# A change to a kernel

A Trainium2 kernel in raw Bass for eight cores. Each change is traced through the code before it is run; then its result is given, and at the end why.

## The inputs

From the reference program:

~~~python
kernel_name = 'mk_seq_postln_d1_jaxref_2048_d12554'
def setup_inputs(seed: int = 0):
    np.random.seed(seed)
    _w = jnp.asarray
    def _L0_attn_setup():
        import jax, jax.numpy as jnp
        import numpy as np
        B, S, H = (4, 2048, 2048)
        key = jax.random.key(seed)
        k1, k2, k3 = jax.random.split(key, 3)
        xav_qkv = float(np.sqrt(6.0 / (H + 3 * H)))
        xav_out = float(np.sqrt(6.0 / (H + H)))
        return {'hidden_states': jax.random.normal(k1, (B, S, H), dtype=jnp.float32), 'w_qkv': jax.random.uniform(k2, (3 * H, H), minval=-xav_qkv, maxval=xav_qkv, dtype=jnp.float32), 'b_qkv': jnp.zeros((3 * H,), dtype=jnp.float32), 'w_out': jax.random.uniform(k3, (H, H), minval=-xav_out, maxval=xav_out, dtype=jnp.float32), 'b_out': jnp.zeros((H,), dtype=jnp.float32)}
    _L0_attn_in = _L0_attn_setup()
    def _L0_ffn_setup():
        import jax, jax.numpy as jnp
        import numpy as np
        BLOCK = 64
        def dequant4bit(q, scale):
            return (q.astype(jnp.float32) - 7.5) * jnp.repeat(scale, BLOCK, axis=1)
        key = jax.random.key(seed)
        ks = jax.random.split(key, 11)
        B, S, D, H, R = (4, 2048, 2048, 8192, 16)
        return {'x1': jax.random.normal(ks[0], (B, S, D), jnp.float32), 'w_up_q': jax.random.randint(ks[1], (H, D), 0, 16, dtype=jnp.int32), 'w_up_scale': jax.random.uniform(ks[2], (H, D // BLOCK), jnp.float32) * 0.02, 'b_up': jax.random.normal(ks[3], (H,), jnp.float32) * 0.01, 'w_up_lora_a': jax.random.normal(ks[4], (D, R), jnp.float32) * 0.02, 'w_up_lora_b': jax.random.normal(ks[5], (R, H), jnp.float32) * 0.02, 'w_down_q': jax.random.randint(ks[6], (D, H), 0, 16, dtype=jnp.int32), 'w_down_scale': jax.random.uniform(ks[7], (D, H // BLOCK), jnp.float32) * 0.02, 'b_down': jax.random.normal(ks[8], (D,), jnp.float32) * 0.01, 'w_down_lora_a': jax.random.normal(ks[9], (H, R), jnp.float32) * 0.02, 'w_down_lora_b': jax.random.normal(ks[10], (R, D), jnp.float32) * 0.02}
    _L0_ffn_in = _L0_ffn_setup()
    _d = {
        "L0_attn_hidden_states": _L0_attn_in["hidden_states"],
        "L0_attn_w_qkv": _L0_attn_in["w_qkv"],
        "L0_attn_b_qkv": _L0_attn_in["b_qkv"],
        "L0_attn_w_out": _L0_attn_in["w_out"],
        "L0_attn_b_out": _L0_attn_in["b_out"],
        "L0_ffn_w_up_q": _L0_ffn_in["w_up_q"],
        "L0_ffn_w_up_scale": _L0_ffn_in["w_up_scale"],
        "L0_ffn_b_up": _L0_ffn_in["b_up"],
        "L0_ffn_w_up_lora_a": _L0_ffn_in["w_up_lora_a"],
        "L0_ffn_w_up_lora_b": _L0_ffn_in["w_up_lora_b"],
        "L0_ffn_w_down_q": _L0_ffn_in["w_down_q"],
        "L0_ffn_w_down_scale": _L0_ffn_in["w_down_scale"],
        "L0_ffn_b_down": _L0_ffn_in["b_down"],
        "L0_ffn_w_down_lora_a": _L0_ffn_in["w_down_lora_a"],
        "L0_ffn_w_down_lora_b": _L0_ffn_in["w_down_lora_b"],
    }
    _x0 = _d["L0_attn_hidden_states"]
    _d["L0_attn_hidden_states"] = jax.random.normal(jax.random.fold_in(jax.random.key(seed), 1), (4, 2048, 2048), dtype=_x0.dtype)
    del _x0
    return _d
~~~

## The kernel

This version passes the check below. Parts that the changes do not touch are left out, as marked.

~~~python
import contextlib
import numpy as np
import concourse.bass as bass
import concourse.mybir as mybir
from concourse.bass_utils import run_bass_kernel_spmd
F32 = mybir.dt.float32
BF16 = mybir.dt.bfloat16
I8 = mybir.dt.int8
AF = mybir.ActivationFunctionType
ALU = mybir.AluOpType
AX = mybir.AxisListType
EPS = 1e-5
D = 2048
T = 2048
TO = 1024
FF = 8192
R = 16
DC = D // 128
NCH = 40
RING = 7
NU = 64
NUNIT = 4 * NU
NW = 4
NQ = 3
NL = 16
LAST = NUNIT - NL
def unit_at(p):
    base = LAST - 3 * NL
    if p < base:
        return p
    g, r = divmod(p - base, 4)
    return base + 3 * g + r if r < 3 else LAST + g
PLACE = {unit_at(p): p for p in range(NUNIT)}
def build_program():
    nc = bass.Bass("TRN2", target_bir_lowering=False)
    RSQH = float(1.0 / np.sqrt(D))
    def din(name, shape, dtype=F32):
        return nc.dram_tensor(name, shape, dtype, kind="ExternalInput")
    xq = din("xq", [128, DC * TO])
    xo = din("xo", [128, DC * TO])
    xn = din("xn", [8, 128, 4096])
    xres = din("xres", [TO, D])
    wq0 = din("wq0", [128, DC * 512])
    wq1 = din("wq1", [6, 128, 4096])
    wk = din("wk", [8, 128, 4096])
    wv = din("wv", [8, 128, 4096])
    wo = din("wo", [8, 128, 4096])
    bq = din("bq", [128, DC])
    bk = din("bk", [128, DC])
    bv = din("bv", [128, DC])
    bo = din("bo", [D])
    ident = din("ident", [128, 128])
    upq = din("upq", [NU, 128, 2048], I8)
# ... lines 54 to 62 left out
    y = nc.dram_tensor("y", [TO, D], F32, kind="ExternalOutput")
    LIMIT = 212800
    ARENA = nc.bump_sbuf(LIMIT)[0]
    SIZE = {F32: 4, BF16: 2, I8: 1}
    top = [0]
    def sb(name, n, dtype, at=None):
        start = top[0] if at is None else at
        end = start + (n * SIZE[dtype] + 31) // 32 * 32
        if at is None:
            top[0] = end
        assert end <= LIMIT, f"{name} overflows sbuf ({end})"
        return nc.alloc_sbuf_tensor_at(name, [128, n], dtype, offset=ARENA + start)
    s_bq, s_bv = sb("s_bq", DC, F32), sb("s_bv", DC, F32)
# ... lines 76 to 98 left out
    KB = 1024
    R1 = top[0]
    R2, R3, R4 = R1 + 32 * KB, R1 + 64 * KB, R1 + 96 * KB
    CH = R1 + 128 * KB
    PW = CH + RING * 8 * KB
    s_xq = sb("s_xq", DC * TO, BF16, R1)
    s_xo = sb("s_xo", DC * TO, BF16, R2)
    s_qt = sb("s_qt", DC * TO, BF16, R3)
    s_qk = sb("s_qk", DC * TO, BF16, R4)
    s_pt = sb("s_pt", DC * TO, BF16, R3)
    s_px = sb("s_px", DC * TO, BF16, R4)
    s_ctx = sb("s_ctx", DC * TO, BF16, R1)
    s_ch = [sb(f"s_ch{i}", 4096, BF16, CH + i * 8 * KB) for i in range(RING)]
    s_p = [sb(f"s_p{i}", T, BF16, PW + i * 4 * KB) for i in range(2)]
    s_h = [sb(f"s_h{i}", D, F32, R2 + i * 8 * KB) for i in range(8)]
    s_bo = sb("s_bo", D, F32, PW)
# ... lines 115 to 120 left out
    s_w = [sb(f"s_w{i}", 2048, BF16, CH + 40 * KB + i * 4 * KB) for i in range(NW)]
    s_l = [sb(f"s_l{i}", 2048, BF16, (R4 if i < 8 else R2) + i % 8 * 4 * KB) for i in range(NL)]
    s_q = [sb(f"s_q{i}", 2048, I8, CH + i * 2 * KB) for i in range(NQ)]
    s_su = [sb(f"s_su{i}", 256, F32, CH + 6 * KB + i * KB) for i in range(2)]
    def cols(b, n):
        return b[:, :].rearrange("p (c o) -> p c o", o=n)
    xq_v, xo_v, qt_v, qk_v = (cols(b, TO) for b in (s_xq, s_xo, s_qt, s_qk))
    pt_v, px_v, ctx_v, xt_v = (cols(b, TO) for b in (s_pt, s_px, s_ctx, s_xt))
    ch512 = [cols(b, 512) for b in s_ch]
    ch256 = [cols(b, 256) for b in s_ch]
    wu_v = [cols(b, 128) for b in s_w]
    wd_v = [cols(b, 512) for b in s_w]
    ld_v = [cols(b, 512) for b in s_l]
    qu_v = [cols(b, 128) for b in s_q]
    qd_v = [cols(b, 512) for b in s_q]
    aup_v, adn_v = cols(s_aup, R), cols(s_adn, R)
    xq_d, xo_d = (t[:, :].rearrange("p (c t) -> p c t", t=TO) for t in (xq, xo))
    wq0_d = wq0[:, :].rearrange("p (c o) -> p c o", o=512)
    def x2(u):
        return (s_x2a if u < 32 else s_x2b)[:, (u % 32) * 512:(u % 32) * 512 + 512]
    with contextlib.ExitStack() as stack:
        en = stack.enter_context
        ps = en(nc.psum_tensor("ps", [128, 4096], F32))
        def bank(b):
            return ps[:, b * 512:(b + 1) * 512]
        def bank16(b):
            return ps[:, b * 512:(b + 1) * 512].bitcast(BF16).rearrange("p (c t) -> p c t", t=128)
        def S(name):
            return en(nc.semaphore(name))
        def SS(name, n):
            return [S(f"{name}{i}") for i in range(n)]
        d_c, d_cc, d_z = S("d_c"), S("d_cc"), S("d_z")
        d_x0, d_w0 = SS("d_x0_", 8), SS("d_w0_", 8)
        d_xo, d_ch, d_xr = S("d_xo"), SS("d_ch", RING), SS("d_xr", 8)
        d_bo, d_bd, d_sd = S("d_bo"), S("d_bd"), S("d_sd")
        d_q, d_su = SS("d_q", NQ), SS("d_su", 2)
        d_ya, d_yb = S("d_ya"), S("d_yb")
        pe_t0, pe_t1 = S("pe_t0"), S("pe_t1")
        pe_r, pe_s, pe_tr = S("pe_r"), S("pe_s"), S("pe_tr")
        pe_o, pe_x = S("pe_o"), S("pe_x")
        pe_l1, pe_l2, pe_u, pe_w, pe_d = S("pe_l1"), S("pe_l2"), S("pe_u"), S("pe_w"), S("pe_d")
        ac_t, ac_tr, ac_exp, ac_std, ac_x = S("ac_t"), S("ac_tr"), S("ac_exp"), S("ac_std"), S("ac_x")
        ac_xb, ac_h = S("ac_xb"), S("ac_h")
        ac_l1, ac_l2, ac_u, ac_y = S("ac_l1"), S("ac_l2"), S("ac_u"), S("ac_y")
        dv_i, dv_t, dv_r, dv_m4, dv_m, dv_mr, dv_nb = (S(n) for n in ("dv_i", "dv_t", "dv_r", "dv_m4", "dv_m", "dv_mr", "dv_nb"))
        dv_rs, dv_n, dv_tr, dv_h, dv_bn, dv_mv, dv_rstd = (S(n) for n in ("dv_rs", "dv_n", "dv_tr", "dv_h", "dv_bn", "dv_mv", "dv_rstd"))
        dv_x, dv_q, dv_d, dv_nmr, dv_y = (S(n) for n in ("dv_x", "dv_q", "dv_d", "dv_nmr", "dv_y"))
        po_b, po_d = S("po_b"), S("po_d")
        def pair(g):
            return g % 4 if g < 32 else (1, 0, 3, 2)[g % 4]
        def key_blocks(qt):
            return (0, 1, 2, 3) if qt < 2 else (2, 3, 0, 1)
        def up_bank(hf, u):
            return (4 * ((u // 4) % 2) + u % 4 + 4 * hf) % 8
        def dn_bank(hf, db, t):
            return (4 * ((db + 1) % 2) + t + 4 * hf) % 8
        def prog_pool(g):
            def chunk(k):
                if k >= RING:
                    if k - RING < 32:
                        g.wait_ge(pe_t1, max(4, 2 * (k - RING) + 2))
                    else:
                        g.wait_ge(pe_o, 8 * ((k - RING - 32) // 2 + 1))
                src = wq1[k - 2] if k < 8 else (wk, xn, wv, wo)[k // 8 - 1][k % 8]
                g.dma_start(s_ch[k % RING][:, :], src).then_inc(d_ch[k % RING], 16)
            for i in range(8):
                g.dma_start(xq_v[:, 2 * i:2 * i + 2, :], xq_d[:, 2 * i:2 * i + 2, :]).then_inc(d_x0[i], 16)
                g.dma_start(ch512[i // 4][:, 2 * (i % 4):2 * (i % 4) + 2, :], wq0_d[:, 2 * i:2 * i + 2, :]).then_inc(d_w0[i], 16)
            chunk(2)
            chunk(3)
            g.dma_start(s_id[:, :], ident[:, :]).then_inc(d_cc, 16)
            g.dma_start(s_bk[:, :], bk[:, :]).then_inc(d_cc, 16)
            g.dma_start(s_aup[:, :], aup[:, :]).then_inc(d_cc, 16)
            g.dma_start(s_adn[:, :], adn[:, :]).then_inc(d_cc, 16)
            for k in range(4, 7):
                chunk(k)
            g.wait_ge(dv_i, 3)
            for j in range(4):
                g.dma_start(s_bupl[32 * j:32 * j + R, :], bupl[j]).then_inc(d_z, 16)
                g.dma_start(s_bdnl[32 * j:32 * j + R, :], bdnl[:, :]).then_inc(d_z, 16)
            for k in range(7, 15):
                chunk(k)
                for c in (2 * (k - 7), 2 * (k - 7) + 1):
                    g.dma_start(xo_v[:, c, :], xo_d[:, c, :]).then_inc(d_xo, 16)
            for k in range(15, 27):
                chunk(k)
            for t in range(8):
                if t == 4:
                    for k in range(27, 34):
                        chunk(k)
                g.wait_ge(d_xr[t], 16)
                g.wait_ge(d_bo, 16)
                g.tensor_tensor(s_h[t][:, :], s_h[t][:, :], s_bo[:, :], ALU.add).then_inc(po_b, 1)
            for k in range(34, NCH):
                chunk(k)
            g.wait_ge(d_bd, 16)
            for t in range(8):
                g.wait_ge(ac_h, t + 1)
                g.tensor_tensor(s_h[t][:, :], s_h[t][:, :], s_bdn[:, :], ALU.add).then_inc(po_d, 1)
        def prog_sync(s):
            s.dma_start(s_bq[:, :], bq[:, :]).then_inc(d_c, 16)
            s.dma_start(s_bv[:, :], bv[:, :]).then_inc(d_c, 16)
            s.dma_start(s_bup[:, :], bup[:, :]).then_inc(d_c, 16)
            s.wait_ge(pe_s, 32)
# ... lines 225 to 227 left out
            s.dma_start(s_bo[:, :], bo[:].partition_broadcast(128)).then_inc(d_bo, 16)
            s.wait_ge(pe_t0, 48)
            s.wait_ge(pe_t1, 48)
            for t in range(4, 8):
                s.dma_start(s_h[t][:, :], xres[t * 128:(t + 1) * 128, :]).then_inc(d_xr[t], 16)
# ... lines 233 to 235 left out
            for p in range(NUNIT):
# ... lines 237 to 243 left out
                if p >= NQ:
                    s.wait_ge(dv_q, p - NQ + 1)
                s.dma_start(s_q[p % NQ][:, :], upq[i] if i < NU else dnq[i - NU]).then_inc(d_q[p % NQ], 16)
                if p == 48:
                    s.wait_ge(po_d, 8)
# ... lines 249 to 253 left out
            s.wait_ge(d_yb, 16 * 8)
        def prog_pe(t):
            def chunk_ready(k):
                t.wait_ge(d_ch[k % RING], 16 * ((k - 2) // RING + 1 if k % RING < 2 else k // RING + 1))
            def mm(b, w, x, first, last):
                return t.matmul(bank(b), w, x, start=first, stop=last)
            for c in range(DC):
                if c % 2 == 0:
                    t.wait_ge(d_x0[c // 2], 16)
                    t.wait_ge(d_w0[c // 2], 16)
                for o in range(4):
                    for qb in range(2):
                        m = mm(2 * o + qb, ch512[c // 8][:, c % 8, o * 128:(o + 1) * 128],
                               xq_v[:, c, qb * 512:qb * 512 + 512], c == 0, c == DC - 1)
                        if c == DC - 1:
                            m.then_inc(pe_t1 if qb else pe_t0, 1)
            def tile(G, k, half, source, ready=None):
                b = 2 * pair(G)
                chunk_ready(k)
                t.wait_ge(ac_t, G - 3)
                t.wait_ge(dv_t, G - 3)
                for c in range(DC):
                    if ready is not None:
                        t.wait_ge(ac_t, ready + c + 1)
                        t.wait_ge(dv_t, ready + c + 1)
                    for qb in range(2):
                        m = mm(b + qb, ch256[k % RING][:, c, half * 128:half * 128 + 128],
                               source[:, c, qb * 512:qb * 512 + 512], c == 0, c == DC - 1)
                        if c == DC - 1:
                            m.then_inc(pe_t1 if qb else pe_t0, 1)
            for G in range(4, 16):
                tile(G, G // 2, G % 2, xq_v)
            for G in range(16, 32):
                tile(G, G // 2, G % 2, qt_v, 0 if G == 16 else None)
            t.wait_ge(ac_t, 31)
            t.wait_ge(d_cc, 16 * 4)
            for qt in range(8):
                for c in range(DC):
                    m = t.matmul(ps[:, 4 * 512 + qt:4 * 512 + qt + 1], qt_v[:, c, qt * 128:(qt + 1) * 128],
                                 s_bk[:, c:c + 1], start=(c == 0), stop=(c == DC - 1))
            m.then_inc(pe_r, 1)
            def transposes(qt):
                t.wait_ge(dv_n, qt + 1)
                for hb in range(2):
                    for i in range(8):
                        kc = 8 * hb + i
                        m = t.transpose(bank16(4 * (qt % 2) + hb)[:, i, :], s_p[qt % 2][:, kc * 128:(kc + 1) * 128], s_id[:, :])
                    m.then_inc(pe_tr, 1)
            t.wait_ge(d_xo, 16 * DC)
            for qt in range(8):
                if qt == 0:
                    t.wait_ge(ac_t, 32)
                    t.wait_ge(dv_t, 32)
                elif qt == 1:
                    t.wait_ge(dv_r, 1)
                else:
                    t.wait_ge(ac_exp, qt - 1)
                for i, kb in enumerate(key_blocks(qt)):
                    if qt >= 2 and i == 2:
                        t.wait_ge(ac_tr, qt - 1)
                        t.wait_ge(dv_tr, qt - 1)
                    for c in range(DC):
# ... lines 316 to 318 left out
                if qt:
                    transposes(qt - 1)
            def px(G, qb):
                k = G // 2
                chunk_ready(k)
                t.wait_ge(ac_tr, 4 * qb + 4)
                t.wait_ge(dv_tr, 4 * qb + 4)
                for c in range(DC):
                    m = mm(2 * pair(G) + qb, ch256[k % RING][:, c, (G % 2) * 128:(G % 2) * 128 + 128],
                           pt_v[:, c, qb * 512:qb * 512 + 512], c == 0, c == DC - 1)
                m.then_inc(pe_t1 if qb else pe_t0, 1)
            t.wait_ge(ac_exp, 7)
            px(32, 0)
            t.wait_ge(ac_tr, 7)
            t.wait_ge(dv_tr, 7)
            px(33, 0)
            transposes(7)
            px(32, 1)
            px(33, 1)
            t.wait_ge(ac_exp, 8)
            t.wait_ge(ac_tr, 8)
            t.wait_ge(dv_tr, 8)
            for G in range(34, 48):
# ... lines 342 to 344 left out
            def norm_transposes(i):
                t.wait_ge(ac_xb, i + 1)
                if i >= 2:
                    t.wait_ge(ac_x, i - 1)
                    t.wait_ge(dv_x, i - 1)
                for hb in range(2):
                    for j in range(8):
                        c = 8 * hb + j
                        m = t.transpose(bank16(4 + 2 * (i % 2) + hb)[:, j, :], s_xb[i % 2][:, c * 128:(c + 1) * 128], s_id[:, :])
                    m.then_inc(pe_x, 1)
            for sl in range(4):
                for i in range(8):
                    h = 8 * sl + i
                    if h < 2:
                        t.wait_ge(dv_t if h else ac_t, 62)
                    elif h == 4:
                        t.wait_ge(dv_t, 64)
                    if h >= 4:
                        t.wait_ge(dv_h, h - 3)
                    for c in range(DC):
                        if i == 0 and c % 8 == 0:
                            chunk_ready(32 + 2 * sl + c // 8)
                        if h == 0:
                            t.wait_ge(ac_t, 48 + c + 1)
                        m = mm(h % 4, ctx_v[:, c, i * 128:(i + 1) * 128], ch512[(32 + 2 * sl + c // 8) % RING][:, c % 8, :],
                               c == 0, c == DC - 1)
                    m.then_inc(pe_o, 1)
                    if sl == 3 and i >= 2:
                        norm_transposes(i - 2)
            t.wait_ge(d_z, 16 * 8)
            for hf in range(2):
                h0 = hf * 512
                t.wait_ge(ac_x, 4 * (hf + 1))
                t.wait_ge(dv_x, 4 * (hf + 1))
                t.wait_ge(dv_h, 32)
# ... lines 380 to 385 left out
                for u in range(NU):
# ... lines 387 to 390 left out
                    if u == 4:
                        if hf:
                            t.wait_ge(dv_d, 16)
                        else:
                            t.wait_ge(ac_x, 8)
                            t.wait_ge(dv_x, 8)
                    if u >= 8:
# ... lines 398 to 431 left out
            for i in range(4):
                for u in range(NU):
                    if i == 0 and u % 4 == 0:
                        t.wait_ge(dv_q, PLACE[LAST + u // 4] + 1)
                    mm(dn_bank(1, 3, i), x2(u)[:, i * 128:(i + 1) * 128], ld_v[u // 4][:, u % 4, :], u == 0, False)
                mm(dn_bank(1, 3, i), s_t2[:, i * 128:(i + 1) * 128], s_bdnl[:, 3 * 512:4 * 512], False, True).then_inc(pe_d, 1)
        def prog_act(a):
            def std(i):
                a.wait_ge(dv_mv, i + 1)
                a.activation(s_std[:, i:i + 1], s_mv[:, 2 * i + 1:2 * i + 2], AF.Sqrt, bias=s_eps[:, 0:1]).then_inc(ac_std, 1)
            def normed(i):
                a.wait_ge(dv_nmr, i + 1)
                if i >= 2:
                    a.wait_ge(pe_x, 2 * (i - 1))
                a.activation(s_xb[i % 2][:, :], s_h[i][:, :], AF.Identity, scale=s_rstd[:, i:i + 1],
                             bias=s_nmr[:, i:i + 1]).then_inc(ac_xb, 1)
            def norm_transposed(i):
                a.wait_ge(pe_x, 2 * i + 1)
                a.activation(xt_v[:, 0:8, i * 128:(i + 1) * 128], bank16(4 + 2 * (i % 2)), AF.Copy).then_inc(ac_x, 1)
            def residual(i):
                a.activation(s_h[i][:, :], s_h[i][:, :], AF.Identity, scale=s_rstd[:, i:i + 1],
                             bias=s_nmr[:, i:i + 1]).then_inc(ac_h, 1)
            def store(i, c0, done):
                a.wait_ge(dv_nmr, 9 + i)
                a.activation(s_h[i][:, c0:D], s_h[i][:, c0:D], AF.Identity, scale=s_rstd[:, 8 + i:9 + i],
                             bias=s_nmr[:, 8 + i:9 + i]).then_inc(ac_y, 1)
                a.wait_ge(ac_y, i + 1)
                a.dma_start(y[i * 128:(i + 1) * 128, c0:D], s_h[i][:, c0:D]).then_inc(done, 16)
            a.wait_ge(d_c, 16 * 3)
            a.wait_ge(dv_i, 3)
            for G in range(32):
                a.wait_ge(pe_t0, G + 1)
                if G < 16:
                    a.activation(qt_v[:, G, 0:512], bank(2 * pair(G)), AF.Identity, bias=s_bq[:, G:G + 1]).then_inc(ac_t, 1)
                else:
                    a.activation(qk_v[:, G - 16, 0:512], bank(2 * pair(G)), AF.Copy).then_inc(ac_t, 1)
            def transposed(qt):
                a.wait_ge(pe_tr, 2 * qt + 1)
                a.activation(pt_v[:, 0:8, qt * 128:(qt + 1) * 128], bank16(4 * (qt % 2)), AF.Copy).then_inc(ac_tr, 1)
            for qt in range(8):
                a.wait_ge(dv_nb, qt + 1)
                if qt >= 2:
                    a.wait_ge(pe_tr, 2 * (qt - 1))
                b = 4 * (qt % 2) * 512
                a.activation(s_p[qt % 2][:, :], ps[:, b:b + 2048], AF.Exp, bias=s_nb[:, qt:qt + 1], scale=RSQH,
                             accum_out=s_sum[:, qt:qt + 1]).then_inc(ac_exp, 1)
                if qt:
                    transposed(qt - 1)
            a.wait_ge(pe_t0, 33)
            a.activation(px_v[:, 0, 0:512], bank(2 * pair(32)), AF.Copy).then_inc(ac_t, 1)
            a.wait_ge(pe_t0, 34)
            a.activation(px_v[:, 1, 0:512], bank(2 * pair(33)), AF.Copy).then_inc(ac_t, 1)
            transposed(7)
            for G in range(34, 64):
                a.wait_ge(pe_t0, G + 1)
                if G < 48:
                    a.activation(px_v[:, G - 32, 0:512], bank(2 * pair(G)), AF.Copy).then_inc(ac_t, 1)
                else:
                    a.activation(ctx_v[:, G - 48, 0:512], bank(2 * pair(G)), AF.Identity, bias=s_bv[:, G - 48:G - 47]).then_inc(ac_t, 1)
            for i in range(8):
                std(i)
                normed(i)
                if i >= 2:
                    norm_transposed(i - 2)
            for hf in range(2):
                b1, b2 = (3 + 4 * hf) % 8, 4 * hf
                a.wait_ge(pe_l1, hf + 1)
                for j in range(4):
                    a.activation(s_t1[32 * j:32 * j + R, :], bank(b1)[0:R, :], AF.Copy).then_inc(ac_l1, 1)
                if hf == 0:
                    norm_transposed(6)
                    norm_transposed(7)
                for u in range(NU):
                    a.wait_ge(pe_u, hf * NU + u + 1)
                    a.activation(x2(u), bank(up_bank(hf, u)), AF.Relu, bias=s_bup[:, u:u + 1]).then_inc(ac_u, 1)
                    if hf == 0 and u % 4 == 3 and 3 < u < 36:
                        residual(u // 4 - 1)
# ... lines 509 to 515 left out
                for j in range(4):
                    a.activation(s_t2[32 * j:32 * j + R, :], bank(b2)[32 * j:32 * j + R, :], AF.Copy).then_inc(ac_l2, 1)
            for i in range(4, 8):
                std(8 + i)
                store(i, 1024, d_yb)
        def prog_dve(v):
            def transposed(qt):
                v.wait_ge(pe_tr, 2 * qt + 2)
                v.tensor_copy(pt_v[:, 8:16, qt * 128:(qt + 1) * 128], bank16(4 * (qt % 2) + 1)).then_inc(dv_tr, 1)
# ... lines 525 to 546 left out
            def stats(k, i, blk):
                v.bn_stats(s_bn[:, (i * 4 + blk) * 6:(i * 4 + blk) * 6 + 6], s_h[i][:, blk * 512:(blk + 1) * 512]).then_inc(dv_bn, 1)
            def moments(k, i):
                v.bn_aggr(s_mv[:, 2 * k:2 * k + 2], s_bn[:, i * 24:(i + 1) * 24]).then_inc(dv_mv, 1)
            def rstd(k):
                v.wait_ge(ac_std, k + 1)
                v.reciprocal(s_rstd[:, k:k + 1], s_std[:, k:k + 1]).then_inc(dv_rstd, 1)
            def offset(k):
                v.wait_ge(dv_rstd, k + 1)
                v.tensor_scalar(s_nmr[:, k:k + 1], s_mv[:, 2 * k:2 * k + 1], s_rstd[:, k:k + 1], -1.0,
                                ALU.mult, ALU.mult).then_inc(dv_nmr, 1)
            def norm_transposed(i):
                v.wait_ge(pe_x, 2 * i + 2)
                v.tensor_copy(xt_v[:, 8:16, i * 128:(i + 1) * 128], bank16(5 + 2 * (i % 2))).then_inc(dv_x, 1)
            def second(i, c1):
                rstd(8 + i)
                offset(8 + i)
                if c1:
                    v.tensor_scalar(s_h[i][:, 0:c1], s_h[i][:, 0:c1], s_mv[:, 16 + 2 * i:17 + 2 * i], s_rstd[:, 8 + i:9 + i],
                                    ALU.subtract, ALU.mult).then_inc(dv_y, 1)
            v.memset(s_eps[:, :], EPS).then_inc(dv_i, 1)
            v.memset(s_bdnl[:, :], 0.0).then_inc(dv_i, 1)
            v.memset(s_t2[:, :], 0.0).then_inc(dv_i, 1)
            v.wait_ge(d_c, 16 * 3)
            for G in range(32):
                v.wait_ge(pe_t1, G + 1)
                if G < 16:
                    v.tensor_scalar(qt_v[:, G, 512:1024], bank(2 * pair(G) + 1), s_bq[:, G:G + 1], None, ALU.add).then_inc(dv_t, 1)
                else:
                    v.tensor_copy(qk_v[:, G - 16, 512:1024], bank(2 * pair(G) + 1)).then_inc(dv_t, 1)
            v.wait_ge(pe_r, 1)
            v.tensor_copy(s_r[:, :], ps[:, 2048:2056]).then_inc(dv_r, 1)
            for qt in range(8):
                b = 4 * (qt % 2)
                for i, kb in enumerate(key_blocks(qt)):
                    v.wait_ge(pe_s, 4 * qt + i + 1)
                    v.reduce_max(s_m4[:, 4 * qt + i:4 * qt + i + 1], bank(b + kb), AX.X).then_inc(dv_m4, 1)
                v.wait_ge(dv_m4, 4 * qt + 4)
                v.reduce_max(s_m[:, qt:qt + 1], s_m4[:, 4 * qt:4 * qt + 4], AX.X).then_inc(dv_m, 1)
                v.wait_ge(dv_r, 1)
                v.wait_ge(dv_m, qt + 1)
                v.tensor_tensor(s_mr[:, qt:qt + 1], s_m[:, qt:qt + 1], s_r[:, qt:qt + 1], ALU.add).then_inc(dv_mr, 1)
                v.wait_ge(dv_mr, qt + 1)
                v.tensor_scalar(s_nb[:, qt:qt + 1], s_r[:, qt:qt + 1], s_mr[:, qt:qt + 1], RSQH,
                                ALU.subtract, ALU.mult).then_inc(dv_nb, 1)
                if qt:
                    transposed(qt - 1)
                v.wait_ge(ac_exp, qt + 1)
                v.reciprocal(s_rs[:, qt:qt + 1], s_sum[:, qt:qt + 1]).then_inc(dv_rs, 1)
                v.wait_ge(dv_rs, qt + 1)
                v.tensor_scalar(s_p[qt % 2][:, :], s_p[qt % 2][:, :], s_rs[:, qt:qt + 1], None, ALU.mult).then_inc(dv_n, 1)
            transposed(7)
            for G in range(32, 64):
                v.wait_ge(pe_t1, G + 1)
                if G < 48:
                    v.tensor_copy(px_v[:, G - 32, 512:1024], bank(2 * pair(G) + 1)).then_inc(dv_t, 1)
                else:
                    v.tensor_scalar(ctx_v[:, G - 48, 512:1024], bank(2 * pair(G) + 1), s_bv[:, G - 48:G - 47], None,
                                    ALU.add).then_inc(dv_t, 1)
            for sl in range(4):
                for i in range(8):
                    h = 8 * sl + i
                    v.wait_ge(pe_o, h + 1)
                    if sl == 0:
                        v.wait_ge(po_b, i + 1)
                    hb = s_h[i][:, sl * 512:(sl + 1) * 512]
                    v.tensor_tensor(hb, bank(h % 4), hb, ALU.add).then_inc(dv_h, 1)
                    v.wait_ge(dv_h, h + 1)
                    stats(h, i, sl)
# ... lines 616 to 624 left out
            def block_end(hf, db, j):
                i, k = 4 * hf + j, hf * 16 + db * 4 + j
                v.wait_ge(pe_d, k + 1)
                v.wait_ge(po_d, i + 1)
                hb = s_h[i][:, db * 512:(db + 1) * 512]
                v.tensor_tensor(hb, bank(dn_bank(hf, db, j)), hb, ALU.add).then_inc(dv_d, 1)
                v.wait_ge(dv_d, k + 1)
                stats(32 + k, i, db)
                if db == 3:
                    v.wait_ge(dv_bn, 32 + k + 1)
                    moments(8 + i, i)
# ... lines 636 to 659 left out
def column_order():
    return np.arange(D).reshape(128, DC).T.reshape(-1)
def lay_out_shared(w_qkv, b_qkv, w_out, b_out, w_up_q, w_up_scale, b_up, a_up, b_upl, w_dn_q, w_dn_scale, b_dn, a_dn, b_dnl):
    f32 = np.float32
    j = column_order()
    def arr(a):
        return np.asarray(a, dtype=f32)
    def flat(a, *shape):
        return np.ascontiguousarray(a).reshape(shape)
    def chunks(w):
        return flat(w.reshape(16, 128, 8, 256).transpose(2, 1, 0, 3), 8, 128, 4096)
    w_qkv, b_qkv = arr(w_qkv), arr(b_qkv)
    wqT = w_qkv[:D].T
    return {
        "wq0": flat(wqT[:, :512].reshape(16, 128, 512).transpose(1, 0, 2), 128, 8192),
        "wq1": np.ascontiguousarray(chunks(wqT)[2:]),
        "wk": chunks(w_qkv[D:2 * D]),
        "wv": chunks(w_qkv[2 * D:].T),
        "wo": flat(arr(w_out)[j].T.reshape(2, 8, 128, 4, 512).transpose(3, 0, 2, 1, 4), 8, 128, 4096),
        "bq": flat(b_qkv[:D].reshape(16, 128).T, 128, 16),
        "bk": flat(b_qkv[D:2 * D].reshape(16, 128).T, 128, 16),
        "bv": flat(b_qkv[2 * D:].reshape(16, 128).T, 128, 16),
        "bo": flat(arr(b_out)[j], D),
        "ident": np.eye(128, dtype=f32),
        "upq": flat(np.asarray(w_up_q).astype(np.int8).reshape(128, 64, 128, 16).transpose(1, 2, 3, 0), 64, 128, 2048),
# ... lines 685 to 689 left out
        "dns": flat(arr(w_dn_scale)[j].T, 128, D),
        "adn": flat(arr(a_dn), 128, 1024),
        "bdnl": flat(arr(b_dnl)[:, j], 16, D),
        "bdn": flat(arr(b_dn)[j], D),
    }
def lay_out_tokens(x, half):
    own, other = x[half * TO:(half + 1) * TO], x[(1 - half) * TO:(2 - half) * TO]
    def transposed(a):
        return np.ascontiguousarray(a.T.reshape(16, 128, TO).transpose(1, 0, 2)).reshape(128, 16 * TO)
    both = np.concatenate([own, other], axis=0)
    return {
        "xq": transposed(own),
        "xo": transposed(other),
        "xn": np.ascontiguousarray(both.reshape(16, 128, 8, 256).transpose(2, 1, 0, 3)).reshape(8, 128, 4096),
        "xres": np.ascontiguousarray(own[:, column_order()]),
    }
def kernel(L0_attn_hidden_states, L0_attn_w_qkv, L0_attn_b_qkv, L0_attn_w_out,
# ... lines 707 to 725 left out
~~~

## The check

Each version is built for the chip and then run in the instruction-level simulator with its race detector on. The run must end, and the outputs must be finite and agree with the reference within bounds. A version can fail by a data race, a semaphore race, a deadlock, NaN or inf, wrong values, a read of memory that it has not written, or a refusal by the build. The simulator fills memory that was never written with NaN and refuses most reads of bytes that still belong to an earlier tile.

## Change 1, to the kernel above

~~~diff
--- before.py
+++ after.py
@@ -36,11 +36,11 @@
     RSQH = float(1.0 / np.sqrt(D))
     def din(name, shape, dtype=F32):
         return nc.dram_tensor(name, shape, dtype, kind="ExternalInput")
-    xq = din("xq", [128, DC * TO])
-    xo = din("xo", [128, DC * TO])
+    xq = din("xq", [DC, 128, TO])
+    xo = din("xo", [DC, 128, TO])
     xn = din("xn", [8, 128, 4096])
     xres = din("xres", [TO, D])
-    wq0 = din("wq0", [128, DC * 512])
+    wq0 = din("wq0", [DC, 128, 512])
     wq1 = din("wq1", [6, 128, 4096])
     wk = din("wk", [8, 128, 4096])
     wv = din("wv", [8, 128, 4096])
@@ -105,6 +105,7 @@
     s_xo = sb("s_xo", DC * TO, BF16, R2)
     s_qt = sb("s_qt", DC * TO, BF16, R3)
     s_qk = sb("s_qk", DC * TO, BF16, R4)
+    s_qa = sb("s_qa", 8 * TO, F32, R4)
     s_pt = sb("s_pt", DC * TO, BF16, R3)
     s_px = sb("s_px", DC * TO, BF16, R4)
     s_ctx = sb("s_ctx", DC * TO, BF16, R1)
@@ -126,6 +127,7 @@
         return b[:, :].rearrange("p (c o) -> p c o", o=n)
     xq_v, xo_v, qt_v, qk_v = (cols(b, TO) for b in (s_xq, s_xo, s_qt, s_qk))
     pt_v, px_v, ctx_v, xt_v = (cols(b, TO) for b in (s_pt, s_px, s_ctx, s_xt))
+    qa_v = cols(s_qa, TO)
     ch512 = [cols(b, 512) for b in s_ch]
     ch256 = [cols(b, 256) for b in s_ch]
     wu_v = [cols(b, 128) for b in s_w]
@@ -134,8 +136,6 @@
     qu_v = [cols(b, 128) for b in s_q]
     qd_v = [cols(b, 512) for b in s_q]
     aup_v, adn_v = cols(s_aup, R), cols(s_adn, R)
-    xq_d, xo_d = (t[:, :].rearrange("p (c t) -> p c t", t=TO) for t in (xq, xo))
-    wq0_d = wq0[:, :].rearrange("p (c o) -> p c o", o=512)
     def x2(u):
         return (s_x2a if u < 32 else s_x2b)[:, (u % 32) * 512:(u % 32) * 512 + 512]
     with contextlib.ExitStack() as stack:
@@ -150,19 +150,22 @@
         def SS(name, n):
             return [S(f"{name}{i}") for i in range(n)]
         d_c, d_cc, d_z = S("d_c"), S("d_cc"), S("d_z")
-        d_x0, d_w0 = SS("d_x0_", 8), SS("d_w0_", 8)
+        d_x0, d_w0 = SS("d_x0_", DC), SS("d_w0_", DC)
+        d_wa = SS("d_wa", 2)
         d_xo, d_ch, d_xr = S("d_xo"), SS("d_ch", RING), SS("d_xr", 8)
         d_bo, d_bd, d_sd = S("d_bo"), S("d_bd"), S("d_sd")
         d_q, d_su = SS("d_q", NQ), SS("d_su", 2)
         d_ya, d_yb = S("d_ya"), S("d_yb")
         pe_t0, pe_t1 = S("pe_t0"), S("pe_t1")
+        pe_a0, pe_a1 = S("pe_a0"), S("pe_a1")
         pe_r, pe_s, pe_tr = S("pe_r"), S("pe_s"), S("pe_tr")
         pe_o, pe_x = S("pe_o"), S("pe_x")
         pe_l1, pe_l2, pe_u, pe_w, pe_d = S("pe_l1"), S("pe_l2"), S("pe_u"), S("pe_w"), S("pe_d")
-        ac_t, ac_tr, ac_exp, ac_std, ac_x = S("ac_t"), S("ac_tr"), S("ac_exp"), S("ac_std"), S("ac_x")
+        ev_t0, ev_t1, ev_a0, ev_a1 = S("ev_t0"), S("ev_t1"), S("ev_a0"), S("ev_a1")
+        ac_tr, ac_exp, ac_std, ac_x = S("ac_tr"), S("ac_exp"), S("ac_std"), S("ac_x")
         ac_xb, ac_h = S("ac_xb"), S("ac_h")
         ac_l1, ac_l2, ac_u, ac_y = S("ac_l1"), S("ac_l2"), S("ac_u"), S("ac_y")
-        dv_i, dv_t, dv_r, dv_m4, dv_m, dv_mr, dv_nb = (S(n) for n in ("dv_i", "dv_t", "dv_r", "dv_m4", "dv_m", "dv_mr", "dv_nb"))
+        dv_i, dv_r, dv_m4, dv_m, dv_mr, dv_nb = (S(n) for n in ("dv_i", "dv_r", "dv_m4", "dv_m", "dv_mr", "dv_nb"))
         dv_rs, dv_n, dv_tr, dv_h, dv_bn, dv_mv, dv_rstd = (S(n) for n in ("dv_rs", "dv_n", "dv_tr", "dv_h", "dv_bn", "dv_mv", "dv_rstd"))
         dv_x, dv_q, dv_d, dv_nmr, dv_y = (S(n) for n in ("dv_x", "dv_q", "dv_d", "dv_nmr", "dv_y"))
         po_b, po_d = S("po_b"), S("po_d")
@@ -183,17 +186,18 @@
                         g.wait_ge(pe_o, 8 * ((k - RING - 32) // 2 + 1))
                 src = wq1[k - 2] if k < 8 else (wk, xn, wv, wo)[k // 8 - 1][k % 8]
                 g.dma_start(s_ch[k % RING][:, :], src).then_inc(d_ch[k % RING], 16)
-            for i in range(8):
-                g.dma_start(xq_v[:, 2 * i:2 * i + 2, :], xq_d[:, 2 * i:2 * i + 2, :]).then_inc(d_x0[i], 16)
-                g.dma_start(ch512[i // 4][:, 2 * (i % 4):2 * (i % 4) + 2, :], wq0_d[:, 2 * i:2 * i + 2, :]).then_inc(d_w0[i], 16)
-            chunk(2)
-            chunk(3)
+            for hc in range(2):
+                for c in range(8 * hc, 8 * hc + 8):
+                    g.dma_start(xq_v[:, c, :], xq[c]).then_inc(d_x0[c], 16)
+                    g.dma_start(ch512[c // 8][:, c % 8, :], wq0[c]).then_inc(d_w0[c], 16)
+                for k in (2, 3):
+                    g.dma_start(s_ch[k][:, 2048 * hc:2048 * hc + 2048], wq1[k - 2][:, 2048 * hc:2048 * hc + 2048]).then_inc(d_ch[k] if hc else d_wa[k - 2], 16)
+            for k in range(4, 7):
+                chunk(k)
             g.dma_start(s_id[:, :], ident[:, :]).then_inc(d_cc, 16)
             g.dma_start(s_bk[:, :], bk[:, :]).then_inc(d_cc, 16)
             g.dma_start(s_aup[:, :], aup[:, :]).then_inc(d_cc, 16)
             g.dma_start(s_adn[:, :], adn[:, :]).then_inc(d_cc, 16)
-            for k in range(4, 7):
-                chunk(k)
             g.wait_ge(dv_i, 3)
             for j in range(4):
                 g.dma_start(s_bupl[32 * j:32 * j + R, :], bupl[j]).then_inc(d_z, 16)
@@ -201,7 +205,7 @@
             for k in range(7, 15):
                 chunk(k)
                 for c in (2 * (k - 7), 2 * (k - 7) + 1):
-                    g.dma_start(xo_v[:, c, :], xo_d[:, c, :]).then_inc(d_xo, 16)
+                    g.dma_start(xo_v[:, c, :], xo[c]).then_inc(d_xo, 16)
             for k in range(15, 27):
                 chunk(k)
             for t in range(8):
@@ -257,35 +261,56 @@
                 t.wait_ge(d_ch[k % RING], 16 * ((k - 2) // RING + 1 if k % RING < 2 else k // RING + 1))
             def mm(b, w, x, first, last):
                 return t.matmul(bank(b), w, x, start=first, stop=last)
-            for c in range(DC):
-                if c % 2 == 0:
-                    t.wait_ge(d_x0[c // 2], 16)
-                    t.wait_ge(d_w0[c // 2], 16)
-                for o in range(4):
-                    for qb in range(2):
-                        m = mm(2 * o + qb, ch512[c // 8][:, c % 8, o * 128:(o + 1) * 128],
-                               xq_v[:, c, qb * 512:qb * 512 + 512], c == 0, c == DC - 1)
-                        if c == DC - 1:
-                            m.then_inc(pe_t1 if qb else pe_t0, 1)
+            for hc in range(2):
+                done0, done1 = (pe_t0, pe_t1) if hc else (pe_a0, pe_a1)
+                last = 8 * hc + 7
+                for c in range(8 * hc, 8 * hc + 8):
+                    t.wait_ge(d_x0[c], 16)
+                    t.wait_ge(d_w0[c], 16)
+                    for o in range(4):
+                        if hc and c == 8:
+                            t.wait_ge(ev_a0, 5 + o)
+                            t.wait_ge(ev_a1, 5 + o)
+                        for qb in range(2):
+                            m = mm(2 * o + qb, ch512[c // 8][:, c % 8, o * 128:(o + 1) * 128],
+                                   xq_v[:, c, qb * 512:qb * 512 + 512], c % 8 == 0, c == last)
+                            if c == last:
+                                m.then_inc(done1 if qb else done0, 1)
+                for G in range(4, 8):
+                    k = G // 2
+                    if hc:
+                        chunk_ready(k)
+                        t.wait_ge(ev_t0, G - 3)
+                        t.wait_ge(ev_t1, G - 3)
+                    else:
+                        t.wait_ge(d_wa[k - 2], 16)
+                        t.wait_ge(ev_a0, G - 3)
+                        t.wait_ge(ev_a1, G - 3)
+                    for c in range(8 * hc, 8 * hc + 8):
+                        for qb in range(2):
+                            m = mm(2 * pair(G) + qb, ch256[k][:, c, (G % 2) * 128:(G % 2) * 128 + 128],
+                                   xq_v[:, c, qb * 512:qb * 512 + 512], c % 8 == 0, c == last)
+                            if c == last:
+                                m.then_inc(done1 if qb else done0, 1)
             def tile(G, k, half, source, ready=None):
                 b = 2 * pair(G)
                 chunk_ready(k)
-                t.wait_ge(ac_t, G - 3)
-                t.wait_ge(dv_t, G - 3)
+                t.wait_ge(ev_t0, G - 3)
+                t.wait_ge(ev_t1, G - 3)
                 for c in range(DC):
                     if ready is not None:
-                        t.wait_ge(ac_t, ready + c + 1)
-                        t.wait_ge(dv_t, ready + c + 1)
+                        t.wait_ge(ev_t0, ready + c + 1)
+                        t.wait_ge(ev_t1, ready + c + 1)
                     for qb in range(2):
                         m = mm(b + qb, ch256[k % RING][:, c, half * 128:half * 128 + 128],
                                source[:, c, qb * 512:qb * 512 + 512], c == 0, c == DC - 1)
                         if c == DC - 1:
                             m.then_inc(pe_t1 if qb else pe_t0, 1)
-            for G in range(4, 16):
+            for G in range(8, 16):
                 tile(G, G // 2, G % 2, xq_v)
             for G in range(16, 32):
                 tile(G, G // 2, G % 2, qt_v, 0 if G == 16 else None)
-            t.wait_ge(ac_t, 31)
+            t.wait_ge(ev_t0, 31)
             t.wait_ge(d_cc, 16 * 4)
             for qt in range(8):
                 for c in range(DC):
@@ -302,8 +327,8 @@
             t.wait_ge(d_xo, 16 * DC)
             for qt in range(8):
                 if qt == 0:
-                    t.wait_ge(ac_t, 32)
-                    t.wait_ge(dv_t, 32)
+                    t.wait_ge(ev_t0, 32)
+                    t.wait_ge(ev_t1, 32)
                 elif qt == 1:
                     t.wait_ge(dv_r, 1)
                 else:
@@ -356,16 +381,16 @@
                 for i in range(8):
                     h = 8 * sl + i
                     if h < 2:
-                        t.wait_ge(dv_t if h else ac_t, 62)
+                        t.wait_ge(ev_t1 if h else ev_t0, 62)
                     elif h == 4:
-                        t.wait_ge(dv_t, 64)
+                        t.wait_ge(ev_t1, 64)
                     if h >= 4:
                         t.wait_ge(dv_h, h - 3)
                     for c in range(DC):
                         if i == 0 and c % 8 == 0:
                             chunk_ready(32 + 2 * sl + c // 8)
                         if h == 0:
-                            t.wait_ge(ac_t, 48 + c + 1)
+                            t.wait_ge(ev_t0, 48 + c + 1)
                         m = mm(h % 4, ctx_v[:, c, i * 128:(i + 1) * 128], ch512[(32 + 2 * sl + c // 8) % RING][:, c % 8, :],
                                c == 0, c == DC - 1)
                     m.then_inc(pe_o, 1)
@@ -459,12 +484,16 @@
                 a.dma_start(y[i * 128:(i + 1) * 128, c0:D], s_h[i][:, c0:D]).then_inc(done, 16)
             a.wait_ge(d_c, 16 * 3)
             a.wait_ge(dv_i, 3)
-            for G in range(32):
+            for G in range(8):
+                a.wait_ge(pe_a0, G + 1)
+                a.activation(qa_v[:, G, 0:512], bank(2 * pair(G)), AF.Identity, bias=s_bq[:, G:G + 1]).then_inc(ev_a0, 1)
+            a.wait_ge(ev_t0, 8)
+            for G in range(8, 32):
                 a.wait_ge(pe_t0, G + 1)
                 if G < 16:
-                    a.activation(qt_v[:, G, 0:512], bank(2 * pair(G)), AF.Identity, bias=s_bq[:, G:G + 1]).then_inc(ac_t, 1)
+                    a.activation(qt_v[:, G, 0:512], bank(2 * pair(G)), AF.Identity, bias=s_bq[:, G:G + 1]).then_inc(ev_t0, 1)
                 else:
-                    a.activation(qk_v[:, G - 16, 0:512], bank(2 * pair(G)), AF.Copy).then_inc(ac_t, 1)
+                    a.activation(qk_v[:, G - 16, 0:512], bank(2 * pair(G)), AF.Copy).then_inc(ev_t0, 1)
             def transposed(qt):
                 a.wait_ge(pe_tr, 2 * qt + 1)
                 a.activation(pt_v[:, 0:8, qt * 128:(qt + 1) * 128], bank16(4 * (qt % 2)), AF.Copy).then_inc(ac_tr, 1)
@@ -478,16 +507,16 @@
                 if qt:
                     transposed(qt - 1)
             a.wait_ge(pe_t0, 33)
-            a.activation(px_v[:, 0, 0:512], bank(2 * pair(32)), AF.Copy).then_inc(ac_t, 1)
+            a.activation(px_v[:, 0, 0:512], bank(2 * pair(32)), AF.Copy).then_inc(ev_t0, 1)
             a.wait_ge(pe_t0, 34)
-            a.activation(px_v[:, 1, 0:512], bank(2 * pair(33)), AF.Copy).then_inc(ac_t, 1)
+            a.activation(px_v[:, 1, 0:512], bank(2 * pair(33)), AF.Copy).then_inc(ev_t0, 1)
             transposed(7)
             for G in range(34, 64):
                 a.wait_ge(pe_t0, G + 1)
                 if G < 48:
-                    a.activation(px_v[:, G - 32, 0:512], bank(2 * pair(G)), AF.Copy).then_inc(ac_t, 1)
+                    a.activation(px_v[:, G - 32, 0:512], bank(2 * pair(G)), AF.Copy).then_inc(ev_t0, 1)
                 else:
-                    a.activation(ctx_v[:, G - 48, 0:512], bank(2 * pair(G)), AF.Identity, bias=s_bv[:, G - 48:G - 47]).then_inc(ac_t, 1)
+                    a.activation(ctx_v[:, G - 48, 0:512], bank(2 * pair(G)), AF.Identity, bias=s_bv[:, G - 48:G - 47]).then_inc(ev_t0, 1)
             for i in range(8):
                 std(i)
                 normed(i)
@@ -568,12 +597,22 @@
             v.memset(s_bdnl[:, :], 0.0).then_inc(dv_i, 1)
             v.memset(s_t2[:, :], 0.0).then_inc(dv_i, 1)
             v.wait_ge(d_c, 16 * 3)
-            for G in range(32):
+            for G in range(8):
+                v.wait_ge(pe_a1, G + 1)
+                v.tensor_scalar(qa_v[:, G, 512:1024], bank(2 * pair(G) + 1), s_bq[:, G:G + 1], None, ALU.add).then_inc(ev_a1, 1)
+            for G in range(8):
+                v.wait_ge(pe_t0, G + 1)
+                v.wait_ge(ev_a0, G + 1)
+                v.tensor_tensor(qt_v[:, G, 0:512], bank(2 * pair(G)), qa_v[:, G, 0:512], ALU.add).then_inc(ev_t0, 1)
+                v.wait_ge(pe_t1, G + 1)
+                v.wait_ge(ev_a1, G + 1)
+                v.tensor_tensor(qt_v[:, G, 512:1024], bank(2 * pair(G) + 1), qa_v[:, G, 512:1024], ALU.add).then_inc(ev_t1, 1)
+            for G in range(8, 32):
                 v.wait_ge(pe_t1, G + 1)
                 if G < 16:
-                    v.tensor_scalar(qt_v[:, G, 512:1024], bank(2 * pair(G) + 1), s_bq[:, G:G + 1], None, ALU.add).then_inc(dv_t, 1)
+                    v.tensor_scalar(qt_v[:, G, 512:1024], bank(2 * pair(G) + 1), s_bq[:, G:G + 1], None, ALU.add).then_inc(ev_t1, 1)
                 else:
-                    v.tensor_copy(qk_v[:, G - 16, 512:1024], bank(2 * pair(G) + 1)).then_inc(dv_t, 1)
+                    v.tensor_copy(qk_v[:, G - 16, 512:1024], bank(2 * pair(G) + 1)).then_inc(ev_t1, 1)
             v.wait_ge(pe_r, 1)
             v.tensor_copy(s_r[:, :], ps[:, 2048:2056]).then_inc(dv_r, 1)
             for qt in range(8):
@@ -599,10 +638,10 @@
             for G in range(32, 64):
                 v.wait_ge(pe_t1, G + 1)
                 if G < 48:
-                    v.tensor_copy(px_v[:, G - 32, 512:1024], bank(2 * pair(G) + 1)).then_inc(dv_t, 1)
+                    v.tensor_copy(px_v[:, G - 32, 512:1024], bank(2 * pair(G) + 1)).then_inc(ev_t1, 1)
                 else:
                     v.tensor_scalar(ctx_v[:, G - 48, 512:1024], bank(2 * pair(G) + 1), s_bv[:, G - 48:G - 47], None,
-                                    ALU.add).then_inc(dv_t, 1)
+                                    ALU.add).then_inc(ev_t1, 1)
             for sl in range(4):
                 for i in range(8):
                     h = 8 * sl + i
@@ -671,7 +710,7 @@
     w_qkv, b_qkv = arr(w_qkv), arr(b_qkv)
     wqT = w_qkv[:D].T
     return {
-        "wq0": flat(wqT[:, :512].reshape(16, 128, 512).transpose(1, 0, 2), 128, 8192),
+        "wq0": flat(wqT[:, :512], 16, 128, 512),
         "wq1": np.ascontiguousarray(chunks(wqT)[2:]),
         "wk": chunks(w_qkv[D:2 * D]),
         "wv": chunks(w_qkv[2 * D:].T),
@@ -695,7 +734,7 @@
 def lay_out_tokens(x, half):
     own, other = x[half * TO:(half + 1) * TO], x[(1 - half) * TO:(2 - half) * TO]
     def transposed(a):
-        return np.ascontiguousarray(a.T.reshape(16, 128, TO).transpose(1, 0, 2)).reshape(128, 16 * TO)
+        return np.ascontiguousarray(a.T).reshape(16, 128, TO)
     both = np.concatenate([own, other], axis=0)
     return {
         "xq": transposed(own),
~~~

### Trace

1. Hunks in order.
- DRAM: `xq`, `xo` become `[DC, 128, TO]`, `wq0` becomes `[DC, 128, 512]`.
- `s_qa`, 8*1024 F32, is placed at R4; view `qa_v`. The views `xq_d`, `xo_d`, `wq0_d` go.
- Semaphores: `d_x0`, `d_w0` grow to 16 each; `d_wa` (2), `pe_a0`, `pe_a1`, `ev_t0`, `ev_t1`, `ev_a0`, `ev_a1` appear; `ac_t`, `dv_t` go.
- Pool: chunkwise loads, with slots 2 and 3 loaded in two halves; chunks 4..6 move ahead of the constants; the xo source is `xo[c]`.
- PE: G 0..7 run in two halves of the contraction, all 8 banks; `tile` starts at G=8; waits are renamed.
- ACT and DVE: partial evictions into `qa_v`, DVE sums into `qt_v`, renamed increments.
- Host: layouts of wq0, xq, xo.

2. Layouts. Old wq0 had row p, column c*512+o equal to `wqT[c*128+p, o]`. The new `flat(wqT[:, :512], 16, 128, 512)` makes element [c][p][o] the same value. `a.T` reshaped to (16, 128, TO) gives [c][p][t] = a[t, c*128+p], as the old transpose did. `xq[c]` is [128, 1024] against `xq_v[:, c, :]`, 1024 columns; `wq0[c]` is [128, 512] against `ch512[c // 8][:, c % 8, :]`. The F32 to BF16 cast stays on the Pool queue, where the Trainium skill's DMA page puts casts. Part of `kernel` is left out; the dictionary keys it would pass are unchanged.

3. Space and count. `s_qa` takes 8*1024*4 = 32768 bytes, R4 to R4+32 KB, exactly the span of `s_qk`; with `at` given, `top` does not move. Semaphores: d group 3+16+16+2+1+7+8+3+3+2+2 = 63, pe 14, ev 4, ac 10, dv 18, po 2, total 111, well under the 256 per core.

4. Do the half loads signal correctly? For hc=0, k=2, columns 0..2047 of slot 2 arrive with `d_wa[0]` +16; for hc=1, columns 2048..4095 with `d_ch[2]` +16. `ch256[k][:, c, ...]` has c in 0..7 within columns 0..2047, so PE's `t.wait_ge(d_wa[k - 2], 16)` covers hc=0. For hc=1, `chunk_ready(2)` waits 16*(2//7+1) = 16 on `d_ch[2]`, the only increment so far. Slot 2 is refilled by k=9, whose wait is pe_t1 >= max(4, 6) = 6. `chunk_ready(9)` needs 32, and the first 16 were already complete, because PE consumed that half before pe_t1 reached 6. Each in-flight load has its own meaning on its semaphore.

5. Can a refill overwrite weights still in use? In hc=0 the signals are `pe_a0`/`pe_a1`, so `pe_t1` stays at 0. In hc=1, o=0..3 at c=15 give pe_t1 = 1..4, and G=4..7 give 5..8. k=7 (slot 0) and k=8 (slot 1) wait for 4: slot 0 was last read in hc=0, slot 1 at c=15. k=9 waits for 6, after G=5; k=10 waits for 8, after G=7. The TensorE page states that matmuls complete in program order, so these counts cover the earlier hc=0 reads too.

6. PSUM in the first half. o=0..3 fill banks 0..7. G=4 then overwrites banks 0 and 1 after `ev_a0 >= 1` and `ev_a1 >= 1`: ACT has read bank 0 for G=0, DVE bank 1. G=7 waits for 4 and writes banks 6, 7. In hc=1 at c=8, o waits for `5 + o` on both: o=0 needs the eviction of G=4 (banks 0, 1), o=3 that of G=7. Each new group starts with `c % 8 == 0`, so the flag falls at c=0 and c=8, and the old partial sum is not added twice. Only one group is open per bank.

7. PSUM in the second half. G=4 waits `ev_t0 >= 1` and `ev_t1 >= 1`, raised by DVE after reading banks 0 and 1 for G=0. G=7 waits for 4. `tile(8)` waits for 5, DVE's sums of G=4 out of banks 0, 1. `tile(11)` waits for 8. No bank is written while ACT or DVE still reads it.

8. Can `ev_t0` be raised by two engines in an undetermined order? DVE raises it 8 times, for G=0..7. ACT runs `a.wait_ge(ev_t0, 8)` before its own G=8 increment, and ACT cannot supply any of those 8. So values 1..8 are DVE's and 9 upward ACT's, on every schedule. PE's `ready + c + 1` at G=16 therefore means DVE wrote chunk c for c<8 and ACT for c>=8. `ev_t1` has DVE alone, `ev_a0` ACT alone, `ev_a1` DVE alone.

9. Does a cycle appear? DVE first handles all eight `pe_a1` evictions, and PE produces G=4..7 of hc=0 needing only evictions 1..4. PE enters hc=1 with 5..8 of both, which ACT and DVE supply with no `pe_t` wait before them. DVE's sum G=0 then waits pe_t0 >= 1, from c=15 of hc=1; PE's G=4 waits for sum 0. ACT sits at ev_t0 >= 8, reached through DVE and PE without ACT. On Pool, every load hc=0 and hc=1 need is issued before any wait; `dv_i >= 3` comes from DVE's first three memsets. `d_cc` moves later in the queue but is needed only after G=31. Chain advances.

10. Who writes `s_qa` before it is read? `qa_v[:, G, 0:512]` by ACT, read by DVE after `v.wait_ge(ev_a0, G + 1)`; `qa_v[:, G, 512:1024]` by DVE, read by DVE after `v.wait_ge(ev_a1, G + 1)`. The second wait covers DVE's own write; the VectorE page says the DRAIN does not make a same-engine read after write safe. The bias is added once, in the partial; the sum adds none. Each sum has one PSUM operand and one SBUF operand, within the one-PSUM-input limit of the PSUM page; `s_bq` is covered by `d_c >= 48` on both engines.

11. Does `s_qk`, sharing R4, trample `s_qa`? The first qk write is ACT at G=16 after pe_t0 >= 17. PE's matmuls for G=16 wait `ev_t0 >= 13` and `ev_t1 >= 13`; `ev_t1 >= 8` means all of DVE's reads of `s_qa`, both halves, are complete. DVE's own qk write waits pe_t1 >= 17, the same chain. ACT's partial writes precede the sums through `ev_a0`. Other users of R4 printed (`s_px`, `s_l`) come later still.

12. Remaining renames. `ev_t0 >= 31`, `32`, `62`, `48 + c + 1` and `ev_t1 >= 62`, `64` keep their counts: 8+24 by G=31, then one per G. `pe_t0`/`pe_t1` also keep 8 after G=7. Left-out lines of `prog_act`, `prog_dve` and PE could hold an old name, but nothing printed shows one.

13. Weighing: no fault was found. The riskiest new access is the reuse of R4, where qk overwrites F32 partials that DVE reads; PE's `t.wait_ge(ev_t1, G - 3)` at G=16 closes it. Next comes the shared `ev_t0`, closed by `a.wait_ge(ev_t0, 8)`. The forecast is that the version passes.

Verdict before the run: it passes the check (chance of passing: 91 in 100).

### Result

The version passed the check. It also gave the right result on a Trainium2 chip.

## Why change 1 passed

A near version failed with a semaphore race:

~~~text
SemaphoreRace: Activation (I-11494) increments semaphore 177:ev_t0 from 8 to 9 and is not ordered after PE (I-1329)'s wait for it >= 6, which can be met by DVE (I-9735) (incremented it to 6) and also by this update: on hardware the wait may pass after either.
~~~

From that version to this one:

~~~diff
--- before.py
+++ after.py
@@ -488,4 +488,5 @@
                 a.wait_ge(pe_a0, G + 1)
                 a.activation(qa_v[:, G, 0:512], bank(2 * pair(G)), AF.Identity, bias=s_bq[:, G:G + 1]).then_inc(ev_a0, 1)
+            a.wait_ge(ev_t0, 8)
             for G in range(8, 32):
                 a.wait_ge(pe_t0, G + 1)
~~~

Change 1 lets two engines raise `ev_t0`: DVE for the sums of G 0..7 (`.then_inc(ev_t0, 1)` after `tensor_tensor`) and ACT from G=8 on. A count means one event only if ACT's increments cannot fall among DVE's eight. `a.wait_ge(ev_t0, 8)` before `for G in range(8, 32)` ensures it: ACT supplies none of those eight, so 1..8 are DVE's and 9 onward ACT's.

The near version lacks that line. There ACT's G=8 eviction needs only `pe_t0 >= 9`, and `tile(8)` waits only for `ev_t0 >= 5`. ACT may therefore increment while DVE still owes 6, 7 and 8. The message names ACT's step from 8 to 9 as unordered with PE's wait for 6, most likely `t.wait_ge(ev_t0, G - 3)` at G=9. The deciding rule, that a wait must not be meetable by either of two unordered increments, comes from the message.

PE's adjacent `ev_t1 >= 6` is raised by DVE alone, after its sixth `ev_t0` sum, so bank 2 was likely still safe there; no chip run of the near version is shown. The old code kept `ac_t` for ACT and `dv_t` for DVE, so no sharing arose.

The trace in hindsight. The forecast was right. Step 8 decided it: it asked whether two engines could raise `ev_t0` in an undetermined order and closed it with `a.wait_ge(ev_t0, 8)`, the line whose absence failed the near version. Recounted: 111 semaphores, refill waits 4, 4, 6, 8 for chunks 7 to 10, and eviction counts 5 to 8 before the second half. Step 13 ranked the R4 reuse above the shared semaphore; both are closed by the lines it names. The pass settles the doubt in step 12 about old names in left-out lines, since the version built and ran.

To carry over. When a change makes a second engine increment a semaphore whose intermediate counts are waited on, check that each increment is ordered after every wait that does not count it, or after the increments which that wait counts. Here the second engine's wait for the first engine's full count does this, so that each value has one possible source.
